# A change to a kernel

A Trainium2 kernel in raw Bass. Each change is traced through the code before it is run; then its result is given, and at the end why.

## The inputs

From the reference program:

~~~python
kernel_name = 'mk_decoder_postln_d1_seqx_r2_33f22c'
~~~

The reference program's inputs, by name, type and shape:

~~~text
x: float32 [8, 100, 512]
ctx_1024: float32 [8, 722, 512]
L0_attn_key: float32 [1024, 4, 512]
L0_attn_value: float32 [1024, 4, 512]
L0_attn_u_w: float32 [1024, 512]
L0_attn_u_b: float32 [1024]
L0_attn_v_w: float32 [1024, 512]
L0_attn_v_b: float32 [1024]
L0_attn_o_w: float32 [512, 1024]
L0_attn_o_b: float32 [512]
L0_attn_pos: float32 [8, 1023]
L0_attn_zero: float32 [8, 1]
L0_attn_neg: float32 [8, 1023]
L0_xattn_Wq: float32 [512, 512]
L0_xattn_bq: float32 [512]
L0_xattn_Wk: float32 [512, 512]
L0_xattn_bk: float32 [512]
L0_xattn_Wv: float32 [512, 512]
L0_xattn_bv: float32 [512]
L0_xattn_Wo: float32 [512, 512]
L0_xattn_bo: float32 [512]
L0_ffn_W1: float32 [8, 2048, 512]
L0_ffn_W2: float32 [8, 512, 2048]
L0_ffn_Wr: float32 [8, 512]
~~~

## The kernel

This version passes the check below. Parts that the changes do not touch are left out, as marked.

~~~python
import numpy as np
import concourse.bass as bass
from concourse import mybir
F32 = mybir.dt.float32
F32R = mybir.dt.float32r
I32 = mybir.dt.int32
ALU = mybir.AluOpType
ACT = mybir.ActivationFunctionType
AX = mybir.AxisListType.X
P = 128
N, L, D = 8, 100, 512
T = N * L
HT = T // 2
KD = D // P
TILES = -(-T // P)
FULL = T // P
LAST = T - FULL * P
F1 = 2 * D
MH = F1 // P
BS = P // N
AH, AD = 16, 32
HB = AH * L // 2
G4 = AH // 4
E, DFF = 8, 2048
CAPS = (240, 240, 240, 240, 240, 184, 152, 128)
CMAX = CAPS[0]
CT = -(-CMAX // P)
LASTB = E - 1
CL = CAPS[LASTB]
OFF = [sum(CAPS[:s]) for s in range(E)]
STEPS_OVER = -(-(T - CL) // CL)
MAX_OVER = 10
BLOCKS = E + MAX_OVER
AHEAD = 3
ROWS = -(-(OFF[LASTB] + (2 + MAX_OVER) * CL) // P) * P
RING = 4
EPS = 1e-5
WARM = 5
MASKED = -1e30
V0, U0, U1, V1, O0, O1, WK, CTX0, CTX1, WQ, WV, WO = range(12)
FIRST = 12
ORDER = [(1, 0), (1, 1), (2, 0), (1, 2), (2, 1), (1, 3), (2, 2), (2, 3)]
PER = len(ORDER)
EXTRA = 2
STREAM = [(w, q, 0) for w, q in ORDER[:-1]]
# ... lines 46 to 49 left out
def rows(t):
    return min(P, T - t * P)
def decoder_layer(nc, x_tok, x_feat, pieces, ffn_pieces, u_b, v_b, o_b, mix_taps, bq, bk, bv_bo,
                  router_w, out):
    routed = nc.dram_tensor("routed", (ROWS, D), F32, kind="Internal").ap()
    expert_out = nc.dram_tensor("expert_out", (ROWS, D), F32, kind="Internal").ap()
    top = [-(-nc.sbuf_base // 64) * 64]
    def sb(name, shape, dt=F32, offset=None):
        if offset is None:
            offset = top[0]
            top[0] += -(-int(np.prod(shape[1:])) * 4 // 32) * 32
        return nc.alloc_sbuf_tensor_at(name, list(shape), dt, offset=offset)
    FEAT = KD * T * 4
# ... lines 63 to 90 left out
    def sb_moe(name, shape, dt=F32):
        o = moe_top[0]
        moe_top[0] += int(np.prod(shape[1:])) * 4
        assert moe_top[0] <= region_c
        return sb(name, shape, dt, o)
# ... lines 96 to 118 left out
    before = sb("before", [P, P])
# ... lines 120 to 154 left out
    def sb_router(name, shape, dt=F32):
        o = router_top[0]
        router_top[0] += -(-int(np.prod(shape[1:])) * 4 // 32) * 32
        assert router_top[0] <= region_c + 2 * FEAT
        return sb(name, shape, dt, o)
# ... lines 160 to 182 left out
    which = sb_router("which", [P, E, E])
# ... lines 184 to 193 left out
    bank = nc.alloc_psum_tensor("bank", [P, 8, 512], F32)
    def sem(name):
        return nc.alloc_semaphore(name)
# ... lines 197 to 227 left out
    xg_in = sem("xg_in")
    xgt_mm, xgt_hi, xgt_lo = sem("xgt_mm"), sem("xgt_hi"), sem("xgt_lo")
    g1_mm, cross_out, h_sum = sem("g1_mm"), sem("cross_out"), sem("h_sum")
    h_act, h_split_hi, h_split = sem("h_act"), sem("h_split_hi"), sem("h_split")
# ... lines 232 to 236 left out
    V_ORDER = [0, 4, 5, 6, 1, 2, 3]
    X_PARTS = [(slice(0, 2), slice(0, HT)), (slice(2, KD), slice(0, HT)), (slice(0, KD), slice(HT, T))]
    def v_bank(g, t):
        return 4 + (TILES + t) % 4 if g else (4 + t) % 8
    def released(i):
        if i < FIRST:
            return {U0: (u_mm, 8), V0: (v_mm, TILES), U1: (u_mm, 16), V1: (v_mm, 2 * TILES),
                    O0: (o_mm, TILES), O1: (o_mm, TILES), WK: (kq_mm, 8), CTX0: (va_mm, N // 2),
                    CTX1: (va_mm, N), WQ: (kq_mm, 16), WV: (va_mm, N), WO: (o2_mm, TILES)}[i]
        return expert_piece_released(*STREAM[i - FIRST])
    def expert_piece_released(which, q, g):
        if which == 1:
            return g1_mm, g * 8 + (2 * q + 2)
        return g2_mm, g * 4 + (q + 1)
    def place_of(which, q, g):
        if isinstance(g, int) and (which, q, g) in STREAM:
            i = FIRST + STREAM.index((which, q, g))
            return i % RING, i
        j = ORDER.index((which, q))
        return j % RING, g * PER + (FIRST + len(STREAM) - LASTB * PER + j)
    def cap(g):
        return CAPS[g] if isinstance(g, int) and g < LASTB else CL
    def first_row(g):
        return OFF[g] if isinstance(g, int) else (g - LASTB) * CL + OFF[LASTB]
    def parts(g):
        return [(s, s * P, min(P, cap(g) - s * P)) for s in range(-(-cap(g) // P))]
    def dma_count(g):
        if isinstance(g, int) and g <= LASTB:
            return 16 * sum(len(parts(b)) for b in range(g))
        return (g - LASTB) * 16 + dma_count(LASTB)
    bc = lambda ap, shape: ap.broadcast_to(list(shape))
    def heads8(a, n, r):
        return a[:, n % 2, r * HB:(r + 1) * HB].rearrange("l (h s) -> l h s", s=L)
    with nc.Block() as block:
        @block.sync
        def _(sp):
            def load_piece(i):
                if i >= RING:
                    sp.wait_ge(w_lo, i - RING + 1)
                src = pieces[i] if i < FIRST else ffn_pieces[i - FIRST]
                sp.dma_start(raw[i % RING][:], src).then_inc(w_in[i % RING], 16)
            def load_x(c):
                ks, cols = X_PARTS[c]
                sp.dma_start(x_f[:, ks, cols], x_feat[:, ks, cols]).then_inc(xt_in[c], 16)
# ... lines 281 to 308 left out
            def load_stream(i, expert):
                sp.wait_ge(w_lo, i - RING + 1)
                which, q, _ = STREAM[i - FIRST]
                at = ORDER.index((which, q))
                src = ffn_pieces[at] if expert is None else                     ffn_pieces[bass.ds(expert * PER + at, 1)].rearrange("a p n -> (a p) n")
                sp.dma_start(raw[i % RING][:], src).then_inc(w_in[i % RING], 16)
            def load_ahead(g, j, expert):
                _, i = place_of(*ORDER[0], g)
                sp.wait_ge(w_lo, i + (j - RING + 1))
                src = ffn_pieces[bass.ds(expert * PER + j % PER, 1)].rearrange("a p n -> (a p) n")
                sp.dma_start(raw[j % RING][:], src).then_inc(w_in[j % RING], 16)
            def expert_of(g):
                at = of_block[0:1, g:g + 1] if isinstance(g, int) else of_block[0:1, bass.ds(g, 1)]
                return sp.value_load(at, min_val=0, max_val=E - 1)
# ... lines 323 to 342 left out
            sp.wait_ge(blocks_ready, 1)
            blocks = sp.value_load(n_blocks[0:1, 0:1], min_val=E, max_val=BLOCKS)
            with sp.Fori(LASTB, blocks) as g:
                mine = expert_of(g)
                for j in range(AHEAD, PER):
# ... lines 348 to 354 left out
            sp.wait_ge(out_done, 16 * TILES)
        @block.gpsimd
        def _(pool):
            pool.memset(ident[:], 0.0).then_inc(consts, 1)
            pool.memset(ones[:], 1.0).then_inc(consts, 1)
            pool.memset(before[:], 1.0).then_inc(consts, 1)
            pool.memset(causal[:], 0.0).then_inc(consts, 1)
            pool.memset(lower[:], 1.0).then_inc(consts, 1)
            pool.memset(valid[:], 1.0).then_inc(consts, 1)
            pool.memset(eps_col[:], EPS).then_inc(consts, 1)
            pool.memset(scale_col[:], 0.0).then_inc(consts, 1)
            pool.memset(upto[:], 1.0).then_inc(consts, 1)
            pool.iota(slots[:], [[1, CMAX]], base=1, channel_multiplier=0,
                      allow_small_or_imprecise_dtypes=True).then_inc(consts, 1)
            pool.wait_ge(consts, 10)
            pool.affine_select(out=ident[:], in_=ident[:], compare_op=ALU.not_equal, fill=1.0, base=0,
                               pattern=[[-1, P]], channel_multiplier=1).then_inc(consts, 1)
            pool.affine_select(out=before[:], in_=before[:], compare_op=ALU.is_gt, fill=0.0, base=0,
                               pattern=[[1, P]], channel_multiplier=-1).then_inc(consts, 1)
            pool.affine_select(out=causal[:], in_=causal[:], compare_op=ALU.is_ge, fill=MASKED, base=0,
                               pattern=[[-1, L]], channel_multiplier=1).then_inc(consts, 1)
            pool.affine_select(out=lower[:], in_=lower[:], compare_op=ALU.is_gt, fill=0.0, base=0,
                               pattern=[[1, E], [-1, E]], channel_multiplier=0).then_inc(consts, 1)
            pool.affine_select(out=valid[:, :, 0], in_=valid[:, :, 0], compare_op=ALU.is_ge, fill=0.0,
                               base=T - 1, pattern=[[-P, TILES]], channel_multiplier=-1).then_inc(consts, 1)
            pool.affine_select(out=upto[:], in_=upto[:], compare_op=ALU.is_ge, fill=0.0, base=0,
                               pattern=[[1, E], [-1, E]], channel_multiplier=0).then_inc(consts, 1)
            pool.memset(zeros[:], 0.0).then_inc(zero_set, 1)
            for to, step, base in ((e_row, 1, 0), (e_back, -1, E - 1), (over_at, CL, 0), (over_block, 1, 0)):
                pool.iota(to[:], [[step, to.shape[1]]], base=base, channel_multiplier=0,
                          allow_small_or_imprecise_dtypes=True).then_inc(consts, 1)
            for s in range(E):
                pool.memset(sizes[:, 0, :, s:s + 1], float(CAPS[s])).then_inc(consts, 1)
                pool.memset(sizes[:, 1, :, s:s + 1], float(OFF[s])).then_inc(consts, 1)
            pool.wait_ge(o_bias_in, 16)
            pool.tensor_scalar(o_bias[:], o_bias[:], 0.5, None, ALU.mult).then_inc(half_bias, 1)
            pool.wait_ge(half_bias, 1)
            pool.wait_ge(sq_done, TILES)
            pool.wait_ge(mix_done, 1)
            for t in range(TILES):
                a = x[0:rows(t), t, :]
                pool.tensor_tensor(a, a, o_bias[0:rows(t)], ALU.add).then_inc(res1, 1)
            pool.wait_ge(bias2_in, 16)
            pool.wait_ge(x1t_mm, TILES)
            for r, ts in ((P, slice(0, FULL)), (LAST, slice(FULL, TILES))):
                a = x[0:r, ts, :]
                pool.tensor_tensor(a, a, bc(att_bias[0:r, 1:2, :], a.shape), ALU.add).then_inc(res2, 1)
            for n in range(N):
                for r in range(2):
                    pool.wait_ge(s_max, 2 * n + r + 1)
                    s = heads8(probs, n, r)
                    pool.tensor_tensor(s, s, bc(row_max[:, n % 2, 8 * r:8 * r + 8].unsqueeze(2), [L, 8, L]),
                                       ALU.subtract).then_inc(s_sub, 1)
                pool.wait_ge(s_total, n + 1)
                pool.tensor_tensor(s, s, bc(row_sum[:, n % 2, 8:16].unsqueeze(2), [L, 8, L]), ALU.mult)\
                    .then_inc(s_norm[1], 1)
            pool.wait_ge(w_lo, WO)
            for i in (WO, FIRST, FIRST + 1):
                pool.wait_ge(w_hi, i + 1)
                pool.tensor_tensor(wlo[i % RING][:], raw[i % RING][:], whi[i % RING][:].bitcast(F32), ALU.subtract)\
                    .then_inc(w_lo, 1)
            for t in range(TILES):
                r = rows(t)
                pool.wait_ge(x2_hi_done, t + 1)
                pool.tensor_tensor(x2_lo[0:r, t, :], x[0:r, t, :], x2_hi[0:r, t, :].bitcast(F32), ALU.subtract)\
                    .then_inc(x2_lo_done, 1)
            pool.wait_ge(rows_ready, 1)
            pool.wait_ge(zeroed, ROWS // P * 16)
            for t in range(TILES):
                for to in (row1, row2):
                    pool.indirect_dma_start(
                        out=routed, out_offset=bass.IndirectOffsetOnAxis(ap=to[0:rows(t), t:t + 1], axis=0),
                        in_=x[0:rows(t), t, :], in_offset=None).then_inc(scattered, 16)
            pool.wait_ge(scattered, 32 * TILES)
            def gather(g):
                pool.wait_ge(xgt_mm, g * 2)
                for s, r0, r in parts(g):
                    pool.dma_start(xg[0:r, s, :], routed[bass.ds(first_row(g) + r0, r)]).then_inc(xg_in, 16)
            for g in range(1, LASTB + 1):
                gather(g)
            pool.wait_ge(blocks_ready, 1)
            blocks = pool.value_load(n_blocks[0:1, 0:1], min_val=E, max_val=BLOCKS)
            with pool.Fori(LASTB, blocks) as g:
                gather(g + 1)
            pool.wait_ge(y_out, dma_count(blocks))
            pool.sem_inc(all_out, 1)
            pool.wait_ge(all_out, 1)
            def pick(written):
                for t in range(TILES):
                    for c, frm in enumerate((row1, row2)):
                        pool.indirect_dma_start(
                            out=picked[0:rows(t), t, c, :], out_offset=None, in_=written,
                            in_offset=bass.IndirectOffsetOnAxis(ap=frm[0:rows(t), t:t + 1], axis=0))\
                            .then_inc(pick_in[t][c], 16)
            with pool.If(blocks < E + 1):
                pick(expert_out[0:OFF[LASTB] + CL])
            with pool.Else():
                pick(expert_out)
        @block.scalar
        def _(act):
            def split_hi(i):
                act.wait_ge(w_in[i % RING], 16 * (i // RING + 1))
                if i >= RING:
                    act.wait_ge(*released(i - RING))
                act.activation(whi[i % RING][:], raw[i % RING][:], ACT.Copy).then_inc(w_hi, 1)
            def x_hi(c):
                ks, cols = X_PARTS[c]
                act.wait_ge(xt_in[c], 16)
                act.activation(xf_hi[:, ks, cols], x_f[:, ks, cols], ACT.Copy).then_inc(xf_hi_done, 1)
            def v_silu(g, t):
                act.wait_ge(v_biased, TILES * g + (V_ORDER.index(t) if g == 0 else t) + 1)
                act.activation(v_tok[0:rows(t), t, :], v_tok[0:rows(t), t, :], ACT.Silu).then_inc(v_act, 1)
            def u_silu(g, n):
                j, hf = n // 2, n % 2
                a = u_feat[:, j, hf * HT:(hf + 1) * HT]
                act.wait_ge(u_scaled, 8 * g + n + 1)
                act.activation(a, a, ACT.Silu, bias=ub_col[:, 4 * g + j:4 * g + j + 1]).then_inc(u_act, 1)
            def gated_hi(g, j):
                act.wait_ge(y_gated, 4 * g + j + 1)
                act.activation((gated1_hi if g else gated0_hi)[:, j, :], u_feat[:, j, :], ACT.Copy)\
                   .then_inc(y_hi, 1)
            x_hi(0)
            act.wait_ge(v0_in, 16)
            act.activation(whi[0][:, 0:1024], raw[0][:, 0:1024], ACT.Copy).then_inc(v0_hi, 1)
            x_hi(1)
            act.wait_ge(w_in[0], 16)
            act.activation(whi[0][:, 1024:2048], raw[0][:, 1024:2048], ACT.Copy).then_inc(w_hi, 1)
            x_hi(2)
            act.wait_ge(consts, 15)
            act.wait_ge(x_in, 32)
            for t in range(TILES):
                r = rows(t)
                act.activation(squares[0:r, t, :], x[0:r, t, :], ACT.Square, accum_out=scale_col[0:r, t:t + 1])\
                   .then_inc(sq_done, 1)
            act.wait_ge(sq_done, TILES)
            act.activation(scale_col[:], scale_col[:], ACT.Sqrt, scale=1.0 / D)\
               .then_inc(rms_done, 1)
            split_hi(U0)
            for t in (0, 4, 5):
                v_silu(0, t)
            split_hi(U1)
            for t in (6, 1, 2, 3):
                v_silu(0, t)
            for hf in range(2):
                act.wait_ge(scale_mm, hf + 1)
                act.activation(scale_row[:, hf * HT:(hf + 1) * HT], bank[:, 3 + hf, 0:HT], ACT.Copy)\
                   .then_inc(scale_row_done, 1)
            split_hi(V1)
            act.wait_ge(small_in, 96)
            for n in range(8):
                u_silu(0, n)
            gated_hi(0, 0)
            for j in range(4):
                if j < 3:
                    gated_hi(0, j + 1)
                u_silu(1, 2 * j)
                u_silu(1, 2 * j + 1)
                if j in (0, 2):
                    split_hi(O1 if j else O0)
            split_hi(WK)
            for t in range(TILES):
                v_silu(1, t)
            split_hi(CTX0)
            for j in range(4):
                gated_hi(1, j)
            act.wait_ge(consts, 15)
            for t in range(TILES):
                r = rows(t)
                act.wait_ge(var1, t + 1)
                act.activation(std[0:r, t % 2:t % 2 + 1], mv[0:r, t % 2, 1:2], ACT.Sqrt,
                               bias=eps_col[0:r, :]).then_inc(std1, 1)
            split_hi(CTX1)
            def kq(i):
                c, n = divmod(i, 8)
                j, hf = (n % 4, n // 4)
                act.wait_ge(kq_mm, i + 1)
                to, frm = k_feat[:, j, hf * HT:(hf + 1) * HT], bank[:, 6 + i % 2, 0:HT]
                if c:
                    to = q_feat[:, j, :].rearrange("p (n l) -> p n l", n=N)[:, :, hf * L // 2:(hf + 1) * L // 2]
                    frm = frm.rearrange("p (l n) -> p n l", n=N)
                act.activation(to, frm, ACT.Identity, bias=(bq_col if c else bk_col)[:, j:j + 1])\
                   .then_inc(kq_done, 1)
# ... lines 537 to 549 left out
            def exp_of(n, r):
                act.wait_ge(s_sub, 2 * n + r + 1)
                act.activation(heads8(probs, n, r), heads8(probs, n, r), ACT.Exp, scale=float(AD) ** -0.5)\
                   .then_inc(s_exp, 1)
            def turned(n, r):
                act.wait_ge(pt_mm, 2 * n + r + 1)
                if n >= 2:
                    act.wait_ge(pv_mm, n - 1)
                act.activation(probs_t[:, n % 2, r, :].rearrange("s (j c) -> s j c", j=2),
                               bank[0:L, 4:6, 0:G4 * L], ACT.Copy).then_inc(pt_done, 1)
            def attended_hi(n):
                act.wait_ge(pv_mm, n + 1)
                act.activation(att_hi[:].rearrange("p k (l n) -> p k l n", n=N)[:, :, :, n],
                               bank[:, 7, 0:KD * L].rearrange("p (k c) -> p k c", k=KD), ACT.Copy)\
                   .then_inc(at_hi, 1)
# ... lines 565 to 581 left out
            def x2_out_of_psum(t):
                r = rows(t)
                act.wait_ge(x2t_mm, t + 1)
                act.activation(x2_feat[:, :, t * P:t * P + r],
                               bank[:, 4 + t % 2, :].rearrange("p (k c) -> p k c", k=KD)[:, :, 0:r],
                               ACT.Copy).then_inc(x2t_done, 1)
            def normalise(t, factors, done):
                r, b = rows(t), t % 2
                act.wait_ge(factors, t + 1)
                act.activation(x[0:r, t, :], x[0:r, t, :], ACT.Identity, bias=shift[0:r, b:b + 1],
                               scale=rstd[0:r, b:b + 1]).then_inc(done, 1)
            def x2_halves(t):
                x2_out_of_psum(t)
                act.activation(x2_hi[0:rows(t), t, :], x[0:rows(t), t, :], ACT.Copy).then_inc(x2_hi_done, 1)
# ... lines 596 to 608 left out
            act.activation(lg_exp[:], t_a[:], ACT.Exp).then_inc(lg_exped, 1)
            def xg_halves(g):
                for b in range(2):
                    act.wait_ge(xgt_mm, g * 2 + b + 1)
                    act.activation(xg_cat[:, 2 * b:2 * b + 2, 0, 0:cap(g)],
                                   bank[:, 6 + b, 0:2 * cap(g)].rearrange("p (k c) -> p k c", k=2), ACT.Copy)\
                       .then_inc(xgt_hi, 1)
            def cross_half(g, q, b):
                p, c = 2 * q + b, cap(g)
                act.wait_ge(g1_mm, g * 8 + (p + 1))
                if p >= 2 or not (isinstance(g, int) and g == 0):
                    act.wait_ge(h_sum, g * 8 + (p - 1))
                act.activation(cross[:, b, :, 0:c], bank[:, 2 * b:2 * b + 2, c:2 * c], ACT.Copy).then_inc(cross_out, 1)
            def hidden_silu(g, q, b):
                act.wait_ge(h_sum, g * 8 + (2 * q + b + 1))
                a = hidden[:, q % 2, 2 * b:2 * b + 2, 0:cap(g)]
                act.activation(a, a, ACT.Silu).then_inc(h_act, 1)
            def results(g):
                act.wait_ge(g2_mm, g * 4 + 4)
                n = len(parts(g))
                act.activation(y_sb[:, 0:n, :], bank[:, 4:4 + n, :], ACT.Copy).then_inc(y_read, 1)
                act.wait_ge(y_read, g + 1)
                for s, r0, r in parts(g):
                    act.dma_start(expert_out[bass.ds(first_row(g) + r0, r)], y_sb[0:r, s, :]).then_inc(y_out, 16)
            def stream_hi(i):
                act.wait_ge(w_in[i % RING], 16 * (i // RING + 1))
                act.wait_ge(*released(i - RING))
                act.activation(whi[i % RING][:], raw[i % RING][:], ACT.Copy).then_inc(w_hi, 1)
            def ahead_hi(g, j):
                slot, i = place_of(*ORDER[j % PER], g)
                act.wait_ge(w_in[slot], (g - LASTB) * (16 * PER // RING) + 16 * ((FIRST + len(STREAM) + j) // RING + 1))
                which, q = ORDER[(j - RING) % PER]
                act.wait_ge(*expert_piece_released(which, q, g if j >= RING else g - 1))
                act.activation(whi[slot][:], raw[slot][:], ACT.Copy).then_inc(w_hi, 1)
            def hi_after(which, q, g):
                i = place_of(which, q, g)[1] + AHEAD
                if i < FIRST + len(STREAM):
                    stream_hi(i)
                else:
                    ahead_hi(LASTB, i - FIRST - len(STREAM))
            def w1_step(g, q, next_hi, turn=False):
                next_hi((1, q))
                cross_half(g, q, 0)
                hidden_silu(g, q, 0)
                cross_half(g, q, 1)
                if turn:
                    xg_halves(g + 1)
                hidden_silu(g, q, 1)
            xg_halves(0)
            stream_hi(FIRST + 2)
            for g in range(LASTB):
# ... lines 660 to 669 left out
                nxt((2, 1))
                w1_step(g, 3, nxt, turn=True)
                nxt((2, 2))
            hi_after(2, 3, LASTB - 1)
            act.wait_ge(filled, -(-(ROWS - OFF[LASTB] - CL) // P) * 16)
            blocks = act.value_load(n_blocks[0:1, 0:1], min_val=E, max_val=BLOCKS)
            act.wait_ge(y_out, dma_count(LASTB - 1))
            results(LASTB - 1)
            with act.Fori(LASTB, blocks) as g:
                def w1_units(q, between=None, turn=False):
                    cross_half(g, q, 0)
                    hidden_silu(g, q, 0)
                    if between:
                        ahead_hi(g, between)
                    cross_half(g, q, 1)
                    if turn:
                        xg_halves(g + 1)
                    hidden_silu(g, q, 1)
                w1_units(0, between=3)
                ahead_hi(g, 4)
                w1_units(1)
                ahead_hi(g, 5)
                ahead_hi(g, 6)
                w1_units(2)
                ahead_hi(g, 7)
                ahead_hi(g, 8)
                w1_units(3, turn=True)
                ahead_hi(g, 9)
                ahead_hi(g, 10)
# ... lines 699 to 709 left out
        def _(dve):
            steps = [0]
            def link(ins):
                steps[0] += 1
                ins.then_inc(dve_step, 1)
                dve.wait_ge(dve_step, steps[0])
            def f(ap):
                return ap.bitcast(F32)
            def split_lo(i):
                dve.wait_ge(w_hi, i + 1)
                dve.tensor_tensor(wlo[i % RING][:], raw[i % RING][:], f(whi[i % RING][:]), ALU.subtract)\
                   .then_inc(w_lo, 1)
            def x_lo(c):
                ks, cols = X_PARTS[c]
                dve.wait_ge(xf_hi_done, c + 1)
                dve.tensor_tensor(xf_lo[:, ks, cols], x_f[:, ks, cols], f(xf_hi[:, ks, cols]), ALU.subtract)\
                   .then_inc(xf_lo_done, 1)
            def v_scale(g, t):
                r = rows(t)
                dve.wait_ge(v_mm, TILES * g + t + 1)
                if g and t == 0:
                    dve.wait_ge(y_mm, 4)
                dve.scalar_tensor_tensor(v_tok[0:r, t, :], bank[0:r, v_bank(g, t), :],
                                         scale_col[0:r, t:t + 1], v_bias[0:r, g * 512:(g + 1) * 512],
                                         ALU.mult, ALU.add).then_inc(v_biased, 1)
            def u_scale(g, n):
                j, hf = n // 2, n % 2
                cols = slice(hf * HT, (hf + 1) * HT)
                dve.wait_ge(u_mm, 8 * g + n + 1)
                if g:
                    dve.wait_ge(y_lo, j + 1)
                dve.tensor_tensor(u_feat[:, j, cols], bank[:, n % 4, 0:HT], scale_row[:, cols], ALU.mult)\
                   .then_inc(u_scaled, 1)
            def gate(g, j):
                hi, lo = (gated1_hi, gated1_lo) if g else (gated0_hi, gated0_lo)
                a = 6 if j % 2 == 0 else 4
                dve.wait_ge(y_mm, 4 * g + j + 1)
                dve.wait_ge(u_act, 8 * g + 2 * j + 2)
                for b_, c0 in ((a, 0), (a + 1, 512)):
                    u = u_feat[:, j, c0:min(c0 + 512, T)]
                    ins = dve.tensor_tensor(u, bank[:, b_, 0:u.shape[1]], u, ALU.mult)
                ins.then_inc(y_gated, 1)
                dve.wait_ge(y_hi, 4 * g + j + 1)
                dve.tensor_tensor(lo[:, j, :], u_feat[:, j, :], f(hi[:, j, :]), ALU.subtract).then_inc(y_lo, 1)
# ... lines 754 to 802 left out
            def norm_stats(t, var):
                r, b = rows(t), t % 2
                link(dve.bn_stats(bn[0:r, b, :], x[0:r, t, :]))
                dve.bn_aggr(mv[0:r, b, :], bn[0:r, b, :]).then_inc(var, 1)
            def norm_apply(t, std_done, done):
                r, b = rows(t), t % 2
                dve.wait_ge(std_done, t + 1)
                link(dve.reciprocal(rstd[0:r, b:b + 1], std[0:r, b:b + 1]))
                dve.tensor_scalar(x[0:r, t, :], x[0:r, t, :], mv[0:r, b, 0:1], rstd[0:r, b:b + 1],
                                  ALU.subtract, ALU.mult).then_inc(done, 1)
            def norm_factors(t, std_done, applied, ready):
                r, b = rows(t), t % 2
                dve.wait_ge(std_done, t + 1)
                if t >= 2:
                    dve.wait_ge(applied, t - 1)
                link(dve.reciprocal(rstd[0:r, b:b + 1], std[0:r, b:b + 1]))
                dve.scalar_tensor_tensor(shift[0:r, b:b + 1], mv[0:r, b, 0:1], -1.0, rstd[0:r, b:b + 1],
                                         ALU.mult, ALU.mult).then_inc(ready, 1)
# ... lines 821 to 842 left out
            def values_biased(n):
                dve.wait_ge(va_mm, n + 1)
                if n >= 2:
                    dve.wait_ge(pv_mm, n - 1)
                dve.tensor_tensor(v_att[:, n % 2, :], bank[0:L, 6, :], att_bias[0:L, 0, :], ALU.add)\
                   .then_inc(va_done, 1)
            def scores_masked(n, r):
                dve.wait_ge(s_mm, 2 * n + r + 1)
                if n >= 2:
                    dve.wait_ge(pt_mm, 2 * n + r - 3)
                s = probs[:, n % 2, r * HB:(r + 1) * HB].rearrange("l (j g s) -> l j g s", j=2, g=G4)
                dve.tensor_tensor(s, bank[0:L, 2 * r:2 * r + 2, 0:G4 * L].rearrange("l j (g s) -> l j g s", g=G4),
                                  bc(causal[:].unsqueeze(1).unsqueeze(1), [L, 2, G4, L]), ALU.add)\
                   .then_inc(s_read, 1)
            def scores_max(n, r):
                dve.wait_ge(s_read, 2 * n + r + 1)
                dve.tensor_reduce(row_max[:, n % 2, 8 * r:8 * r + 8], heads8(probs, n, r), AX, ALU.max)\
                   .then_inc(s_max, 1)
            def normalised(n, r):
                total = row_sum[:, n % 2, 8 * r:8 * r + 8]
                dve.wait_ge(s_exp, 2 * n + r + 1)
                link(dve.tensor_reduce(total, heads8(probs, n, r), AX, ALU.add))
                if r:
                    dve.reciprocal(total, total).then_inc(s_total, 1)
                else:
                    link(dve.reciprocal(total, total))
                    dve.tensor_tensor(heads8(probs, n, r), heads8(probs, n, r), bc(total.unsqueeze(2), [L, 8, L]),
                                      ALU.mult).then_inc(s_norm[0], 1)
            def attended_lo(n):
                dve.wait_ge(at_hi, n + 1)
                mine = lambda a: a[:].rearrange("p k (l n) -> p k l n", n=N)[:, :, :, n]
                dve.tensor_tensor(mine(att_lo), bank[:, 7, 0:KD * L].rearrange("p (k c) -> p k c", k=KD),
                                  f(mine(att_hi)), ALU.subtract).then_inc(at_lo, 1)
# ... lines 876 to 966 left out
            link(dve.tensor_tensor(jump[:], over_end[:], n_over[:], ALU.subtract))
            link(dve.tensor_scalar(jump[:], jump[:], float(CL), float(OFF[LASTB] + CL), ALU.mult, ALU.add))
            link(dve.tensor_tensor(jump[:], jump[:], room[:, 0, :], ALU.subtract))
            link(dve.tensor_tensor(jump[:], jump[:], room[:, 1, :], ALU.subtract))
            dve.tensor_tensor(over[:], places[:, 0:TILES, :], bc(room[:, 0:1, :], S3), ALU.is_ge)
            link(dve.tensor_tensor(place[:], places[:, 0:TILES, :], bc(room[:, 1:2, :], S3), ALU.add))
            link(dve.tensor_tensor(over[:], over[:], bc(jump[:].unsqueeze(1), S3), ALU.mult))
            link(dve.tensor_tensor(place[:], place[:], over[:], ALU.add))
            dve.tensor_tensor(over[:], place[:], pick1[:], ALU.mult)
            link(dve.tensor_tensor(over2[:], place[:], pick2[:], ALU.mult))
            with nc.allow_low_precision("whole numbers"):
                dve.tensor_reduce(row1[:], over[:], AX, ALU.add)
                dve.tensor_reduce(row2[:], over2[:], AX, ALU.add).then_inc(rows_ready, 1)
            dve.wait_ge(rows_ready, 1)
            link(dve.tensor_reduce(r_col[:], lg_exp[:], AX, ALU.add))
            link(dve.reciprocal(r_col2[:], r_col[:]))
            link(dve.tensor_tensor(prob[:], lg_exp[:], col(r_col2), ALU.mult))
            dve.tensor_tensor(over[:], pick1[:], prob[:], ALU.mult)
            link(dve.tensor_tensor(over2[:], pick2[:], prob[:], ALU.mult))
            dve.tensor_reduce(gate1[:], over[:], AX, ALU.add)
            link(dve.tensor_reduce(gate2[:], over2[:], AX, ALU.add))
            link(dve.tensor_tensor(r_col[:], gate1[:], gate2[:], ALU.add))
            link(dve.reciprocal(r_col2[:], r_col[:]))
            dve.tensor_tensor(gate1[:], gate1[:], r_col2[:], ALU.mult)
            link(dve.tensor_tensor(gate2[:], gate2[:], r_col2[:], ALU.mult))
            dve.wait_ge(w_lo, FIRST + 2)
            def stream_lo(i):
                dve.wait_ge(w_hi, i + 1)
                dve.tensor_tensor(wlo[i % RING][:], raw[i % RING][:], f(whi[i % RING][:]), ALU.subtract)\
                   .then_inc(w_lo, 1)
            def ahead_lo(g, j):
                slot, i = place_of(*ORDER[j % PER], g)
                dve.wait_ge(w_hi, i + (1 if j < PER else PER + 1))
                dve.tensor_tensor(wlo[slot][:], raw[slot][:], f(whi[slot][:]), ALU.subtract).then_inc(w_lo, 1)
            def lo_after(which, q, g):
                i = place_of(which, q, g)[1] + AHEAD
                if i < FIRST + len(STREAM):
                    stream_lo(i)
                else:
                    ahead_lo(LASTB, i - FIRST - len(STREAM))
            def xg_halves(g):
                c = cap(g)
                for b in range(2):
                    dve.wait_ge(xgt_hi, g * 2 + b + 1)
                    dve.tensor_tensor(xg_cat[:, 2 * b:2 * b + 2, 1, 0:c],
                                      bank[:, 6 + b, 0:2 * c].rearrange("p (k c) -> p k c", k=2),
                                      f(xg_cat[:, 2 * b:2 * b + 2, 0, 0:c]), ALU.subtract).then_inc(xgt_lo, 1)
            def hidden_sum(g, q, b):
                c = cap(g)
                dve.wait_ge(cross_out, g * 8 + (2 * q + b + 1))
                dve.tensor_tensor(hidden[:, q % 2, 2 * b:2 * b + 2, 0:c], bank[:, 2 * b:2 * b + 2, 0:c],
                                  cross[:, b, :, 0:c], ALU.add).then_inc(h_sum, 1)
            def hidden_halves(g, q):
                half, c = q % 2, cap(g)
                dve.wait_ge(h_act, g * 8 + (2 * q + 2))
                if q >= 2 or not (isinstance(g, int) and g == 0):
                    dve.wait_ge(g2_mm, g * 4 + (q - 1))
                dve.tensor_copy(h_hi[:, half, :, 0:c], hidden[:, half, :, 0:c]).then_inc(h_split_hi, 1)
                dve.wait_ge(h_split_hi, g * 4 + (q + 1))
                dve.tensor_tensor(h_lo[:, half, :, 0:c], hidden[:, half, :, 0:c], f(h_hi[:, half, :, 0:c]),
                                  ALU.subtract).then_inc(h_split, 1)
            def w1_step(g, q, next_lo, turn=False):
                next_lo((1, q))
                hidden_sum(g, q, 0)
                hidden_sum(g, q, 1)
                if turn:
                    xg_halves(g + 1)
                hidden_halves(g, q)
            dve.wait_ge(w_lo, FIRST + 2)
            xg_halves(0)
            stream_lo(FIRST + 2)
            for g in range(LASTB):
                nxt = lambda piece, g=g: lo_after(*piece, g)
                w1_step(g, 0, nxt)
                if g:
                    lo_after(2, 3, g - 1)
                w1_step(g, 1, nxt)
                nxt((2, 0))
                w1_step(g, 2, nxt)
                nxt((2, 1))
                w1_step(g, 3, nxt, turn=True)
                nxt((2, 2))
            lo_after(2, 3, LASTB - 1)
            blocks = dve.value_load(n_blocks[0:1, 0:1], min_val=E, max_val=BLOCKS)
            with dve.Fori(LASTB, blocks) as g:
                def w1_units(q, turn=False):
                    hidden_sum(g, q, 0)
                    hidden_sum(g, q, 1)
                    if turn:
                        xg_halves(g + 1)
                    hidden_halves(g, q)
                w1_units(0)
                ahead_lo(g, 3)
                ahead_lo(g, 4)
                w1_units(1)
                ahead_lo(g, 5)
                ahead_lo(g, 6)
                w1_units(2)
                ahead_lo(g, 7)
                w1_units(3, turn=True)
                for j in range(PER, PER + AHEAD):
                    ahead_lo(g, j)
            def step(ins):
                steps[0] += 1
                ins.then_inc(dve_step, 1)
                return steps[0]
            def add_share(t, c, gate, after=None):
                r = rows(t)
                dve.wait_ge(pick_in[t][c], 16)
                if after:
                    dve.wait_ge(dve_step, after)
                return step(dve.scalar_tensor_tensor(x[0:r, t, :], picked[0:r, t, c, :], gate[0:r, t:t + 1],
                                                     x[0:r, t, :], ALU.mult, ALU.add))
            stats = None
            for t in range(TILES + 1):
                if t < TILES:
                    share = add_share(t, 0, gate1)
                if t:
                    q, rq = (t - 1) % 2, rows(t - 1)
                    dve.wait_ge(dve_step, stats)
                    dve.bn_aggr(mv[0:rq, q, :], bn[0:rq, q, :]).then_inc(var3, 1)
                if t < TILES:
                    share = add_share(t, 1, gate2, share)
                if t:
                    dve.wait_ge(std3, t)
                    if t >= 3:
                        dve.wait_ge(out_ready, t - 2)
                    inverse = step(dve.reciprocal(rstd[0:rq, q:q + 1], std[0:rq, q:q + 1]))
                if t < TILES:
                    dve.wait_ge(dve_step, share)
                    stats = step(dve.bn_stats(bn[0:rows(t), t % 2, :], x[0:rows(t), t, :]))
                if t:
                    dve.wait_ge(dve_step, inverse)
                    dve.scalar_tensor_tensor(shift[0:rq, q:q + 1], mv[0:rq, q, 0:1], -1.0, rstd[0:rq, q:q + 1],
                                             ALU.mult, ALU.mult).then_inc(norm3, 1)
        @block.tensor
        def _(pe):
            def wh(i, sub=512):
                return (whi[i % RING][:, 0:KD * sub].rearrange("p (k n) -> p k n", k=KD),
                        wlo[i % RING][:, 0:KD * sub].rearrange("p (k n) -> p k n", k=KD))
            def mm3(o, a, b, first, last):
                pe.matmul(o, a[0], b[0], start=first, stop=False)
                pe.matmul(o, a[0], b[1], start=False, stop=False)
                return pe.matmul(o, a[1], b[0], start=False, stop=last)
            xf = (xf_hi, xf_lo)
            def v_tile(g, t):
                r = rows(t)
                if g:
                    pe.wait_ge(v_biased, TILES + max(t - 3, 0))
                if g and t == 0:
                    pe.wait_ge(y_gated, 4)
                w = wh(V1 if g else V0)
                for k in range(KD):
                    mm = mm3(bank[0:r, v_bank(g, t), :], [a[:, k, t * P:t * P + r] for a in xf],
                             [a[:, k, :] for a in w], k == 0, k == KD - 1)
                mm.then_inc(v_mm, 1)
            def u_half(g, n):
                j, hf = n // 2, n % 2
                if 8 * g + n >= 4:
                    pe.wait_ge(u_scaled, 8 * g + n - 3)
                w = wh(U1 if g else U0)
                for k in range(KD):
                    mm = mm3(bank[:, n % 4, 0:HT], [a[:, k, j * P:(j + 1) * P] for a in w],
                             [a[:, k, hf * HT:(hf + 1) * HT] for a in xf], k == 0, k == KD - 1)
                mm.then_inc(u_mm, 1)
            def mix_head(g, j):
                idx = 4 * g + j
                if idx >= 2:
                    pe.wait_ge(y_gated, idx - 1)
                a = 6 if j % 2 == 0 else 4
                for t in range(TILES):
                    r = rows(t)
                    mm = pe.matmul(bank[:, a + t // 4, (t % 4) * P:(t % 4) * P + r],
                                   v_tok[0:r, t, j * P:(j + 1) * P], mix[0:r, 4 * g + j, 0:r],
                                   start=True, stop=True)
                mm.then_inc(y_mm, 1)
            gated = [(gated0_hi, gated0_lo), (gated1_hi, gated1_lo)]
            def project(t, half):
                r = rows(t)
                if half == 0 and t >= 4:
                    pe.wait_ge(r1_done, t - 3)
                w = wh(O1 if half else O0)
                for k in range(KD):
                    mm = mm3(bank[0:r, t % 4, :], [a[:, k, t * P:t * P + r] for a in gated[half]],
                             [a[:, k, :] for a in w], half == 0 and k == 0, half == 1 and k == KD - 1)
                if half:
                    mm.then_inc(o_mm, 1)
            pe.wait_ge(consts, 10)
            for _ in range(WARM):
                pe.matmul(bank[:, 3, 0:P], ones[:], ones[:], start=True, stop=True)
            w_hi0, w_lo0 = wh(V0)
            EARLY = HT // P
            for kh, hi_ready in ((0, v0_hi), (1, w_hi)):
# ... lines 1160 to 1162 left out
                for t in range(EARLY):
                    for k in ks:
                        pe.matmul(bank[:, 4 + t, :], xf_hi[:, k, t * P:(t + 1) * P], w_hi0[:, k, :],
                                  start=(k == 0), stop=False)
                pe.wait_ge(xf_lo_done, kh + 1)
                for t in range(EARLY):
                    for k in ks:
                        pe.matmul(bank[:, 4 + t, :], xf_lo[:, k, t * P:(t + 1) * P], w_hi0[:, k, :],
                                  start=False, stop=False)
            pe.wait_ge(v0_lo, 1)
            pe.wait_ge(w_lo, V0 + 1)
            for t in range(EARLY):
                for k in range(KD):
                    mm = pe.matmul(bank[:, 4 + t, :], xf_hi[:, k, t * P:(t + 1) * P], w_lo0[:, k, :],
                                   start=False, stop=(k == KD - 1))
                mm.then_inc(v_mm, 1)
            pe.wait_ge(xf_lo_done, 3)
# ... lines 1180 to 1183 left out
            for hf in range(2):
                mm = pe.matmul(bank[:, 3 + hf, 0:HT], ones[:], diag[:, hf * HT:(hf + 1) * HT], start=True, stop=True)
                mm.then_inc(scale_mm, 1)
            pe.wait_ge(w_lo, U0 + 1)
# ... lines 1188 to 1226 left out
            def kq(i, w, src):
                n = i % 8
                j = n % 4
                if i >= 2:
                    pe.wait_ge(kq_done, i - 1)
                for k in range(KD):
                    mm = mm3(bank[:, 6 + i % 2, 0:HT], [a[:, k, j * P:(j + 1) * P] for a in w],
                             [a[:, k, :] for a in src], k == 0, k == KD - 1)
                mm.then_inc(kq_mm, 1)
            ctx = [wh(CTX0, HT), wh(CTX1, HT)]
            ctx_piece = lambda i: CTX1 if i >= 4 else CTX0
            def x1_transpose(t):
                r = rows(t)
                pe.wait_ge(x1_done, t + 1)
                if t >= 2:
                    pe.wait_ge(x1t_lo, t - 1)
                for k in range(KD):
                    mm = pe.transpose(bank[:, 4 + t % 2, k * P:k * P + r], x[0:r, t, k * P:(k + 1) * P],
                                      ident[0:r, 0:r])
                mm.then_inc(x1t_mm, 1)
# ... lines 1247 to 1258 left out
            def values(n):
                if n >= 1:
                    pe.wait_ge(va_done, n)
                if n >= 2:
                    pe.wait_ge(pv_mm, n - 1)
                c0 = (n % 4) * L
                for k in range(KD):
                    mm = mm3(bank[0:L, 6, :], [a[:, k, c0:c0 + L] for a in ctx[n // 4]],
                             [a[:, k, :] for a in wh(WV)], k == 0, k == KD - 1)
                mm.then_inc(va_mm, 1)
            def scores(n):
                cols = slice(n * L, (n + 1) * L)
                for r in range(2):
                    if n >= 1:
                        pe.wait_ge(s_read, 2 * n + r - 1)
                    for g in range(G4):
                        for j in range(2 * r, 2 * r + 2):
                            part = slice(AD * j, AD * (j + 1))
                            mm = pe.matmul(bank[0:L, j, g * L:(g + 1) * L], q_feat[part, g, cols],
                                           k_feat[part, g, cols], start=True, stop=True)
                    mm.then_inc(s_mm, 1)
            def probs_turned(n, r):
                pe.wait_ge(s_norm[r], n + 1)
                if 2 * n + r:
                    pe.wait_ge(pt_done, 2 * n + r)
                for jj in range(2):
                    for g in range(G4):
                        c = ((2 * r + jj) * G4 + g) * L
                        mm = pe.transpose(bank[0:L, 4 + jj, g * L:(g + 1) * L], probs[:, n % 2, c:c + L],
                                          ident[0:L, 0:L])
                mm.then_inc(pt_mm, 1)
            def weighted(n):
# ... lines 1291 to 1294 left out
                for r in range(2):
                    for jj in range(2):
                        j = 2 * r + jj
                        for g in range(G4):
                            h = 4 * g + j
                            c = (jj * G4 + g) * L
                            mm = pe.matmul(bank[AD * j:AD * (j + 1), 7, g * L:(g + 1) * L],
                                           v_att[:, n % 2, h * AD:(h + 1) * AD], probs_t[:, n % 2, r, c:c + L],
                                           start=True, stop=True, tile_position=(0, AD * j))
                mm.then_inc(pv_mm, 1)
            scores(0)
# ... lines 1306 to 1316 left out
            def x2_transpose(t):
                r = rows(t)
                pe.wait_ge(x2_done, t + 1)
                if t >= 2:
                    pe.wait_ge(x2t_done, t - 1)
                for k in range(KD):
                    mm = pe.transpose(bank[:, 4 + t % 2, k * P:k * P + r], x[0:r, t, k * P:(k + 1) * P],
                                      ident[0:r, 0:r])
                mm.then_inc(x2t_mm, 1)
            def route(t):
                r = rows(t)
                pe.wait_ge(x2t_done, t + 1)
                for k in range(KD):
                    mm = pe.matmul(bank[0:r, 7, t * E:(t + 1) * E], x2_feat[:, k, t * P:t * P + r], wr[:, k, :],
                                   start=(k == 0), stop=(k == KD - 1))
                mm.then_inc(lg_mm, 1)
# ... lines 1333 to 1353 left out
            mm = pe.matmul(bank[:, 5, 0:(TILES + 1) * E], before_r[:], sel[:].rearrange("p t e -> p (t e)"),
                           start=True, stop=False)
            for t in range(TILES):
                mm = pe.matmul(bank[:, 5, (t + 1) * E:(TILES + 1) * E], ones_r[:],
                               bc(sel[:, t:t + 1, :], [P, TILES - t, E]), start=False, stop=(t == TILES - 1))
            mm.then_inc(rank_mm, 1)
            def through_w1(g, q, first=False):
                slot, i = place_of(1, q, g)
                c = cap(g)
                pe.wait_ge(w_lo, i + 1)
                w_h, w_l = wh(slot)
                for ft in range(4):
# ... lines 1366 to 1369 left out
                    def w_low(k):
                        pe.matmul(o[:, 0:c], w_l[:, k, ft * P:(ft + 1) * P], xg_cat[:, k, 0, 0:c],
                                  start=False, stop=False)
                    for k in range(KD):
                        if (q, ft, k) == (0, 0, 2):
                            pe.wait_ge(xgt_lo, g * 2 + 2)
                        if k == KD - 1:
                            w_low(k)
# ... lines 1378 to 1381 left out
                    if ft % 2:
                        mm.then_inc(g1_mm, 1)
            def through_w2(g, q, first=False):
                slot, i = place_of(2, q, g)
                pe.wait_ge(w_lo, i + 1)
# ... lines 1387 to 1410 left out
            def turn_rows(g):
                c = cap(g)
                pe.wait_ge(xg_in, dma_count(g + 1) - dma_count(1))
                for b in range(2):
                    pe.wait_ge(xgt_lo, g * 2 + (b - 1))
                    for k in range(2 * b, 2 * b + 2):
                        for s, r0, r in parts(g):
                            at = (k % 2) * c + r0
                            mm = pe.transpose(bank[:, 6 + b, at:at + r], xg[0:r, s, k * P:(k + 1) * P],
                                              ident[0:r, 0:r])
                    mm.then_inc(xgt_mm, 1)
            select_block0()
            for g in range(LASTB):
                first = g == 0
                pe.wait_ge(xgt_lo, g * 2 + 1)
                through_w1(g, 0, first)
                if g:
# ... lines 1428 to 1435 left out
            through_w2(LASTB - 1, 3)
            blocks = pe.value_load(n_blocks[0:1, 0:1], min_val=E, max_val=BLOCKS)
            with pe.Fori(LASTB, blocks) as g:
                pe.wait_ge(xgt_lo, g * 2 + 1)
                through_w1(g, 0)
                through_w1(g, 1)
# ... lines 1442 to 1448 left out
def kernel(x, ctx_1024, L0_attn_key, L0_attn_value, L0_attn_u_w, L0_attn_u_b, L0_attn_v_w, L0_attn_v_b,
# ... lines 1450 to 1454 left out
    def by_k(m):
        return m.reshape(m.shape[0], -1, P).transpose(2, 1, 0)
    def piece(m):
        return by_k(m).reshape(P, -1)
# ... lines 1459 to 1474 left out
    taps = np.tile(np.stack([a[:, N - 1 - j:2 * N - 1 - j] for j in range(N)]).reshape(N, MH * N), (BS, 1))
    def col(b):
        return np.asarray(b).reshape(-1, P).T
# ... lines 1478 to 1484 left out
    arrays = {f"in_{k}": np.ascontiguousarray(v) for k, v in arrays.items()}
    nc = bacc.Bacc("TRN2", target_bir_lowering=False, num_devices=1)
    args = [nc.dram_tensor(k, v.shape, F32, kind="ExternalInput").ap() for k, v in arrays.items()]
    out = nc.dram_tensor("out", (T, D), F32, kind="ExternalOutput").ap()
# ... lines 1489 to 1492 left out
~~~

## The check

Each version is built for the chip and then run in the instruction-level simulator with its race detector on. The run must end, and the outputs must be finite and agree with the reference within bounds. A version can fail by a data race, a semaphore race, a deadlock, NaN or inf, wrong values, a read of memory that it has not written, or a refusal by the build. The simulator fills memory that was never written with NaN and refuses most reads of bytes that still belong to an earlier tile.

## Change 1, to the kernel above

~~~diff
--- before.py
+++ after.py
@@ -437,6 +437,7 @@
             with pool.Fori(LASTB, blocks) as g:
                 gather(g + 1)
             pool.wait_ge(y_out, dma_count(blocks))
+            pool.wait_ge(xgt_lo, blocks * 2 + 2)
             pool.sem_inc(all_out, 1)
             pool.wait_ge(all_out, 1)
             def pick(written):
@@ -1049,21 +1050,23 @@
             lo_after(2, 3, LASTB - 1)
             blocks = dve.value_load(n_blocks[0:1, 0:1], min_val=E, max_val=BLOCKS)
             with dve.Fori(LASTB, blocks) as g:
-                def w1_units(q, turn=False):
+                def sums(q):
                     hidden_sum(g, q, 0)
                     hidden_sum(g, q, 1)
-                    if turn:
-                        xg_halves(g + 1)
-                    hidden_halves(g, q)
-                w1_units(0)
+                sums(0)
+                hidden_halves(g, 0)
                 ahead_lo(g, 3)
+                sums(1)
                 ahead_lo(g, 4)
-                w1_units(1)
+                hidden_halves(g, 1)
                 ahead_lo(g, 5)
+                sums(2)
                 ahead_lo(g, 6)
-                w1_units(2)
+                hidden_halves(g, 2)
                 ahead_lo(g, 7)
-                w1_units(3, turn=True)
+                sums(3)
+                hidden_halves(g, 3)
+                xg_halves(g + 1)
                 for j in range(PER, PER + AHEAD):
                     ahead_lo(g, j)
             def step(ins):
~~~

### Trace

1. Hunks in order.
 - Pool, after `pool.wait_ge(y_out, dma_count(blocks))`: adds `pool.wait_ge(xgt_lo, blocks * 2 + 2)`.
 - DVE dynamic loop: `w1_units` becomes `sums(q)` (two `hidden_sum`), with `hidden_halves` called separately.
 - `sums(1)` moves ahead of `ahead_lo(g, 4)`, and `hidden_halves(g, 1)` follows it.
 - `sums(2)` moves ahead of `ahead_lo(g, 6)`, with `hidden_halves(g, 2)` after it.
 - `xg_halves(g + 1)` moves from before `hidden_halves(g, 3)` to after it. Touched, among others: banks 0-3, 6 and 7, `hidden`, `h_hi`/`h_lo`, `xg_cat`, `wlo`, and semaphores `h_sum`, `h_split`, `w_lo`, `xgt_lo`.

2. Pool wait: is the value reachable? `xg_halves(k)` on DVE increments `xgt_lo` twice. It runs for block 0, for blocks 1..7 from the static turns (g = 0..6), and for g + 1 = 8..blocks from the loop. That is blocks + 1 calls, hence 2*blocks + 2. With blocks = 8 the total is 18 and the wait asks 18; with blocks = 18 both are 38. The last DVE call needs `xgt_hi` 2*blocks + 2 from Act's `xg_halves(g + 1)`, which needs `xgt_mm` from `turn_rows(blocks)`. Its rows come from Pool's `gather(g + 1)` at g = blocks - 1, issued before this wait. The count is met exactly, by one engine's increments. The register expression has the same form as those already passed to `wait_ge`.

3. What does that wait replace? Before, DVE ran the turn before `hidden_halves(g, 3)`, so `h_split` → `through_w2(g, 3)` → `g2_mm` → `results` → `y_out` placed the last xg work before `pick`. Now `h_split` can come first. If `picked` shares bytes with `xg_cat` (allocation lines left out), the new wait orders both last subtractions before the indirect DMAs. `pool.sem_inc(all_out, 1)` follows it, so anything waiting on `all_out` gets the order too. The trailing `ahead_lo` 8..10 already came after `hidden_halves(g, 3)` and gain no new freedom relative to `y_out`.

4. Does DVE deadlock at `sums(1)` ahead of `ahead_lo(g, 4)`? It needs `cross_out` 8g+4 (60 at g = 7). Act reaches `cross_half(g,1,0)` after `ahead_hi(g, 4)`, which waits on `released` (1,0): `g1_mm` 8g+2, and on load 4. SP's load waits `w_lo` i0+1, meaning piece 0's low half, made in the previous trip or the static tail. `through_w1(g, 1)` needs piece 1's `w_lo`, also already made. Act's `hidden_silu(g,1,0)` needs `h_sum` 8g+3, the first of these sums. Nothing here waits for low piece 4, piece (2,1). `ahead_lo(g, 4)` then finds `w_hi` already raised.

5. `sums(2)` ahead of `ahead_lo(g, 6)`: it needs `cross_out` 8g+6. Act must pass `ahead_hi` 5 (`g1_mm` 8g+4) and 6 (released by (2,0): `g2_mm` 4g+1). `through_w2(g, 0)` needs `h_split` 4g+1 from `hidden_halves(g, 0)`, which is done, and low piece 2 from the previous trip. `through_w1(g, 2)` needs low piece 3, done. Load 6 needs low piece 2, done. The PE body's middle is left out; even if `through_w2(g, 1)` preceded `through_w1(g, 2)`, its low piece 4 and `hidden_halves(g, 1)` precede `sums(2)`. The suspicion of a circle ends there.

6. `ahead_lo(g, 7)` and `sums(3)`: Act's `ahead_hi` 7 waits `g1_mm` 8g+6; 8 waits `g2_mm` 4g+2, needing `hidden_halves(g, 1)` and low piece 4, both earlier. Load 8 needs low piece 4. `through_w1(g, 3)` needs low piece 5, earlier. `cross_out` 8g+8 is therefore reachable.

7. Can `hidden_halves(g, 3)` ahead of the turn hang? It waits `h_act` 8g+8. Act runs `cross_half(g,3,1)`, then `xg_halves(g + 1)`, then `hidden_silu(g,3,1)`. Act's turn needs `xgt_mm` 2g+4. `turn_rows(g + 1)` waits `xgt_lo` 2(g+1)+(b-1), i.e. 2g+1 and 2g+2, both supplied by the turn of block g. At g = 7 these are 15 and 16, reached by the static turn at g = 6. No wait there asks for 2g+3. `g2_mm` 4g+2 was already needed by hi 8. After this DVE finds `xgt_hi` 2g+4 raised. On PE, `through_w2(g, 3)` asks `h_split` and low piece 7, both without the turn.

8. Next trip: PE waits `xgt_lo` 2(g+1)+1 and, inside `through_w1` at k = 2, 2(g+1)+2. DVE issues both before `ahead_lo` 8..10, with no dependence on PE's next trip. `ahead_hi(g, 10)` needs `g2_mm` 4g+3, satisfied from `hidden_halves(g, 2)` and low piece 6. Closed.

9. Data hazards of the later turn. Does PE overwrite banks 6/7 before DVE reads them? `turn_rows(g + 2)` waits 2g+3 before bank 6 and 2g+4 before bank 7: exactly the completed reads. Can Act overwrite `xg_cat` high halves while DVE still subtracts them? Act's next turn follows `g1_mm` 8(g+1)+8, which follows PE's `xgt_lo` waits. DVE writes the low halves only after `xgt_hi`, itself after Act's wait for `g1_mm` 8g+8, so block g's W1 reads are complete. `results` reads bank 4 in the loop (128 rows, n = 1), away from banks 6/7.

10. `hidden` and `h_hi`. `sums(1)` rewrites half 1, last read by `hidden_halves(g - 1, 3)`; `h_split` → W2 → `g2_mm` 4g → Act's `ahead_hi(g, 3)` → `cross_out` orders it. `sums(2)` rewrites half 0 after `g2_mm` 4g+1, passed by hi 6 on Act before the cross it waits for. Each `hidden_halves` keeps its `h_act` and `g2_mm` waits. `ahead_lo` writes are gated by `w_hi`, and each high half waited for its slot's release, so moving sums around them exposes no `wlo` slot. The `w_lo` order 3, 4, 5, 6, 7, 8, 9, 10 is unchanged.

11. Tail: DVE shares in `x` wait on `pick_in`, after the new Pool wait. PE's extra `turn_rows(blocks)` is consumed by the final turn as before. The riskiest change is the last `xg_halves` against the pick DMAs, closed by `pool.wait_ge(xgt_lo, blocks * 2 + 2)`. The unseen PE body and allocations are the remaining risk. The forecast is a pass.

Verdict before the run: it passes the check (chance of passing: 88 in 100).

### Result

The version passed the check. It also gave the right result on a Trainium2 chip.

## Why change 1 passed

A near version failed with a data race:

~~~text
RaceCondition: Single-core race (core 0)
WRITE(picked_89) without proper synchronization with prior op READ(xg_cat_83) which is DVE instruction #517, but this WRITE is only synchronized with DVE instructions through #516. The current op is SDMA packets on SWDGE queue 0 (qPoolDynamic) engines 0,1,2,3,4,5,6,7,8,9,10,11,12,13,14,15 (#30 on engine 0).
Prior Instruction I-3386 : DVE TensorTensor wait:S[xgt_hi]>=R[DVE_tmp_3383] out=[dt.float32r@xg_cat_83_set+240:[[1920, 128], [480, 2], [1, 128]]] in=[dt.float32@bank_set+3072:[[4096, 128], [1, 256]], dt.float32@xg_cat_83_set:[[1920, 128], [480, 2], [1, 128]]] op=AluOpType.subtract  update:S[xgt_lo]++1
[cut]
~~~

From that version to this one:

~~~diff
--- before.py
+++ after.py
@@ -438,4 +438,5 @@
                 gather(g + 1)
             pool.wait_ge(y_out, dma_count(blocks))
+            pool.wait_ge(xgt_lo, blocks * 2 + 2)
             pool.sem_inc(all_out, 1)
             pool.wait_ge(all_out, 1)
~~~

The easiest place to break was the tail. The change runs `hidden_halves(g, 3)` before `xg_halves(g + 1)`, so the chain `h_split` to `g2_mm` to `y_out` no longer covers the last turn's subtractions. `pool.wait_ge(y_out, dma_count(blocks))` alone would then let `pick` start while DVE still reads `xg_cat`.

The near version shows this. It lacked `pool.wait_ge(xgt_lo, blocks * 2 + 2)`, and its message sets a write of `picked_89` from `qPoolDynamic` against DVE instruction #517, a subtraction reading `xg_cat_83`, with synchronization only through #516. Offset 3072 is 6*512, so #517 is the bank 6 half (`b = 0`) of a turn; #516 is likely the `h_split` subtraction before it. The clash implies that the two tensors share bytes.

The added wait is exact: the static calls cover blocks 0 to 7 and the loop covers 8 to `blocks`, so `blocks + 1` calls raise `xgt_lo` to 2*`blocks` + 2, only after both final subtractions. The Trainium skill's DMA page supplies the rule: DMA engines do not wait on semaphores; the issuing sequencer waits before dispatch. Pool issues those DMAs, so its wait orders them.

The trace in hindsight. The forecast was right. Step 3 decided it, with step 2's count: 9 calls give 18 at `blocks` 8, and 19 give 38 at 18. The message settles step 3's doubt, "If `picked` shares bytes with `xg_cat` (allocation lines left out)": the two conflict. Step 5 left the PE body's order open and argued both ways; step 7 rested on the left-out part of `through_w2` for its `h_split` wait. The pass settles both for the checked input. A loop running to 18 blocks is not run as far as is printed.

To carry over. When a reorder moves an engine's last reads of a buffer behind the increment that used to cover them, check whether later DMAs into shared bytes are still ordered after them. If a wait on those reads' own semaphore is added on the issuing engine, recount its final value from every static and looped call.
